# A change to a kernel

A Trainium2 kernel in raw Bass. Each change is traced through the code before it is run; then its result is given, and at the end why.

## The inputs

From the reference program:

~~~python
kernel_name = 'mk_flamingo_gated_d1_seqx_r2_65f1e9'
~~~

The reference program's inputs, by name, type and shape:

~~~text
x: float32 [8, 512, 512]
ctx_1024: float32 [8, 512, 512]
g_xattn: float32 [1]
g_ffn: float32 [1]
L0_xattn_w_igate: float32 [4, 1536]
L0_xattn_b_igate: float32 [4]
L0_xattn_w_fgate: float32 [4, 1536]
L0_xattn_b_fgate: float32 [4]
L0_xattn_ln_weight: float32 [512]
L0_ffn_Wg: float32 [8, 512]
L0_ffn_W1: float32 [8, 512, 2048]
L0_ffn_b1: float32 [8, 2048]
L0_ffn_W2: float32 [8, 2048, 512]
L0_ffn_b2: float32 [8, 512]
~~~

## The kernel

This version passes the check below. Parts that the changes do not touch are left out, as marked.

~~~python
from contextlib import ExitStack
import concourse.bass as bass
from concourse import mybir
F32 = mybir.dt.float32
F32R = mybir.dt.float32r
I32 = mybir.dt.int32
BF16 = mybir.dt.bfloat16
ALU = mybir.AluOpType
ACT = mybir.ActivationFunctionType
AX = mybir.AxisListType
P = 128
B, S, D = 8, 512, 512
NH = 4
DH = D // NH
ST = S // P
KT = D // P
E = 8
HID = 2048
HT = HID // P
TOK = B * S
TT = TOK // P
TOPK = 2
CAP = int(round(TOPK * TOK * 1.05 / E))
HI = -(-CAP // P)
RT = 2 * -(-CAP // (2 * HI))
CT = 3
NC = HI // CT
CW = CT * RT
assert HI == CT * NC and CW <= 512 and CAP <= HI * RT
PAD = P
NQ = TOPK * TT
LN_EPS = 1e-5
NORM_EPS = 1e-6
SCORE_SCALE = float(DH) ** -0.5
VW = DH + 2
GR = 2 * NH
# ... lines 37 to 43 stand in the diff
class Chain:
    def __init__(self, engine, signal, turn=0, per_turn=0):
        self.engine, self.sem, self.turn, self.per_turn, self.n = engine, signal, turn, per_turn, 0
# ... lines 47 to 52 left out
def build(nc, x, ctx_in, g_xattn, g_ffn, w_ig, b_ig, w_fg, b_fg, ln_w, w_router, w1, b1, w2, b2, out):
    x_rows = x.rearrange("b (t p) d -> b p t d", p=P)
    ctx_rows = ctx_in.rearrange("b (t p) (h c) -> b t p h c", p=P, h=NH)
    xn_dram = nc.dram_tensor("xn_rows", (TOK + PAD, D), F32, kind="Internal").ap()
    prob_dram = nc.dram_tensor("prob_rows", (TOK + PAD, E), F32, kind="Internal").ap()
    maxima_dram = nc.dram_tensor("maxima_rows", (B, NH * S), F32, kind="Internal").ap()
    out_rows = out[0:TOK, :].rearrange("(b t p) d -> b p t d", b=B, p=P)
    xn_rows = xn_dram[0:TOK, :].rearrange("(b t p) d -> b p t d", b=B, p=P)
    stack = ExitStack()
    with stack:
        def sb(name, shape, dt=F32, where=stack):
            return where.enter_context(nc.sbuf_tensor(name, shape, dt))
        def sem(name):
            return stack.enter_context(nc.semaphore(name))
        PS = stack.enter_context(nc.psum_tensor("PS", [P, 8, 512], F32))
        ident = sb("ident", [P, P])
        b1_all = sb("b1_all", [P, E * HT])
        slot_row = sb("slot_row", [P, E * HI], I32)
# ... lines 71 to 74 left out
        a_mem = ExitStack()
        ones = sb("ones", [P, S], F32, a_mem)
        iota_e = sb("iota_e", [P, E], F32, a_mem)
        iota_p = sb("iota_p", [P, P], F32, a_mem)
        token = sb("token", [P, NQ], F32, a_mem)
        slot_at = sb("slot_at", [P, E * HI], F32, a_mem)
# ... lines 81 to 85 left out
        chosen = sb("chosen", [P, TT, TOPK, E], BF16, a_mem)
        picked = sb("picked", [P, TT // 2, TOPK, E], F32, a_mem)
        carry = sb("carry", [P, TOPK * E], F32, a_mem)
# ... lines 89 to 96 stand in the diff
        tanh_x = sb("tanh_x", [P, 1], F32, a_mem)
        wrouter = sb("wrouter", [P, KT, QUAD], F32, a_mem)
        wgate = sb("wgate", [P, 2 * KT, QUAD], F32, a_mem)
        fold = sb("fold", [P, GR], F32, a_mem)
        g_rows = sb("g_rows", [P, S], F32, a_mem)
        gvec = sb("gvec", [P, D], F32, a_mem)
# ... lines 103 to 112 left out
        small = [sb(f"small{k}", [P, 10, ST * NH], F32, a_mem) for k in range(3)]
        heads = [sb(f"heads{p}", [P, ST, NH, VW], F32, a_mem) for p in range(2)]
        x_back = [sb(f"x_back{p}", [P, ST, D], F32, a_mem) for p in range(2)]
        xn = sb("xn", [P, ST, D], F32, a_mem)
        xnT = sb("xnT", [P, KT, S], F32, a_mem)
        x_front = sb("x_front", [P, ST, D], F32, a_mem)
        qn = sb("qn", [P, ST, D], F32, a_mem)
# ... lines 120 to 141 left out
        w_hi = sb("w_hi", [P, HT, 2 * D], F32R)
        w_lo = sb("w_lo", [P, HT, 2 * D], F32R)
# ... lines 144 to 159 left out
        back_turned = sem("back_turned")
# ... lines 161 to 185 left out
        xn_made = sem("xn_made")
# ... lines 187 to 189 left out
        xn_stored = sem("xn_stored")
# ... lines 191 to 200 left out
        choice_made = sem("choice_made")
        ranks_made = sem("ranks_made")
        carry_made = sem("carry_made")
# ... lines 204 to 210 stand in the diff
        w_upper = sem("w_upper")
        w_ready = sem("w_ready")
        row_in = [sem(f"row_in{i}") for i in range(3)]
# ... lines 214 to 229 left out
        V, A, G, T = nc.vector, nc.scalar, nc.gpsimd, nc.tensor
        N_CONST = 9
        TURN, GATE, SCORE, HEAD = 0, 2, 3, 6
        places = PS[:, HEAD:HEAD + 2, :].rearrange("p b (s c) -> p (b s) c", s=2)
        head_ps = places[:, :, 0:VW]
        gates_ps = PS[:, GATE, 0:ST * GR].rearrange("p (t g) -> p t g", t=ST)
        sums_ps = PS[:, GATE, 32:32 + ST * NH].rearrange("p (t h) -> p t h", t=ST)
        max_ps = PS[:, GATE, 64:64 + ST * NH].rearrange("p (t h) -> p t h", t=ST)
        logit_ps = PS[:, TURN + 1, 0:ST * E].rearrange("p (t e) -> p t e", t=ST)
        def back_ps(t, spread):
            return PS[:, (GATE, SCORE, SCORE + 1, SCORE + 2)[t] if spread else GATE, :]
# ... lines 241 to 244 left out
        score_ps = [PS[:, SCORE, 0:S], PS[:, SCORE + 1, 0:S - P], PS[:, SCORE + 2, 0:S - 2 * P],
                    PS[:, SCORE + 1, S - P:S]]
        def near(b, step):
            return (b[0], b[1] + step)
        def at(b, each, more):
            return b[0] * (2 * each) + (b[1] * each + more)
        def at_own(b, each, more):
# ... lines 252 to 258 stand in the diff
        def rank_ps(g):
            n = (GROUPS[g][1] - GROUPS[g][0]) * ST
            return PS[:, RANKS[g], 0:(n + 1) * TOPK * E].rearrange("p (t c) -> p t c", c=TOPK * E)
        def in_slot(b, n):
            return isinstance(b[0], int) and b[1] == n
        def there(b):
            return not isinstance(b[0], int) or 0 <= b[1] < B
        YB, HB, XB = 0, 3, 6
        STEPS = NC * HT
        TURN_AT = {c * HT + 7 + 2 * t: CT * c + t for c in range(NC) for t in range(CT)}
        AHEAD = 2
        def turns_of(n, last):
            m = TURN_AT.get(n)
            return [] if m is None or (last and m >= HI - CT) else [m]
# ... lines 273 to 275 left out
        from_start = [rows_free, y_taken, y_ready, x1_made, xn_made, *x1_stored, back_turned, back_copied, logits_made, logits_copied]
# ... lines 277 to 279 left out
        def wait_past(eng, signal, value):
            if not isinstance(value, int) or value > 0:
                eng.wait_ge(signal, value)
        def wait_apart(eng, signal, value):
            if isinstance(value, int):
                return wait_past(eng, signal, value)
            eng.wait_ge(signal, value)
            eng.sem_inc(passed, 1)
        def wait_step(eng, e, n):
            c, j = divmod(n, HT)
            if j == HT - 1:
                eng.wait_ge(y_tile, e * HI + CT * (c + 1))
            else:
                eng.wait_ge(y_step, e * (NC * (HT - 1)) + (c * (HT - 1) + j + 1))
        def w_at(j):
            return HT - 1 - j
        def raw_w1(j):
            return raw[:, (j // 2) % 2, 0:2 * D].rearrange("p (k c) -> p k c", k=KT)[:, :, (j % 2) * P:(j % 2 + 1) * P]
        def raw_w2(j):
            return raw[:, (j // 2) % 2, (2 + j % 2) * D:(3 + j % 2) * D]
        block = stack.enter_context(nc.Block())
        @block.sync
        def _(sp):
# ... lines 303 to 310 left out
            def load_back(b):
                p = b[1] % 2
                wait_apart(sp, xn_made, START + at(b, 1, -1))
                wait_apart(sp, x1_stored[p], START + at_own(b, 16, 0))
                sp.dma_start(x_back[p][:, :, :], x_rows[number(b)]).then_inc(x_back_in[p], 16)
# ... lines 316 to 324 left out
            def store_x1(b):
                p = b[1] % 2
                wait_apart(sp, x1_made, START + at(b, 1, 1))
                sp.dma_start(out_rows[number(b)], x_back[p][:, :, :]).then_inc(x1_stored[p], 16)
            def store_xn(b):
                wait_apart(sp, xn_made, START + at(b, 1, 1))
                sp.dma_start(xn_rows[number(b)], xn[:, :, :]).then_inc(xn_stored, 16)
# ... lines 332 to 351 left out
            sp.dma_start(xn_dram[TOK:TOK + PAD, :], zeros[:, :]).then_inc(xn_stored, 16)
            sp.dma_start(out[TOK:TOK + PAD, :], zeros[:, :]).then_inc(pad_stored, 16)
            sp.dma_start(prob_dram[TOK:TOK + PAD, :], zeros[:, 0:E]).then_inc(prob_stored, 16)
            for b in range(-1, 2):
                slot((0, b))
            with sp.Fori(0, (B - 4) // 2) as i:
                slot((i, 2))
                slot((i, 3))
            for b in range(B - 2, B):
                slot((0, b))
            def load_weights(e, g, wait):
                if wait is not None:
                    wait_apart(sp, w_ready, wait)
                sp.dma_start(raw[:, g % 2, 0:2 * D].rearrange("p (k c) -> p k c", k=KT),
                             w1[e].rearrange("(k p) n -> p k n", p=P)[:, :, 2 * g * P:(2 * g + 2) * P]).then_inc(raw_in[g % 2], 16)
                sp.dma_start(raw[:, g % 2, 2 * D:4 * D].rearrange("p (j n) -> p j n", j=2),
                             w2[e, 2 * g * P:(2 * g + 2) * P, :].rearrange("(j p) n -> p j n", p=P)).then_inc(raw_in[g % 2], 16)
            store_x1(near(LAST_BATCH, -1))
# ... lines 370 to 380 stand in the diff
                wait_apart(sp, y_taken, START + e * HI)
                sp.dma_start(b2_row[:, :], b2[e].partition_broadcast(P)).then_inc(b2_in, 16)
            with sp.Fori(0, E - 1) as e:
                load_b2(e)
                for g in range(HT // 2):
                    load_weights(e + 1, g, e * HT + (HT + 2 * (g - 1)))
            load_b2(E - 1)
            sp.wait_ge(y_added, 16 * HI * E)
            for p in range(2):
                sp.wait_ge(x1_stored[p], START + 16 * (B // 2))
            sp.wait_ge(pad_stored, 16)
            sp.wait_ge(xn_stored, 16 * (B + 1))
# ... lines 393 to 395 left out
        def _(pool):
            for s in from_start:
                pool.sem_inc(s, START)
            G.memset(zeros[:, :], 0.0).then_inc(pool_const, 1)
            G.memset(ones[:, :], 1.0).then_inc(pool_const, 1)
            pool.wait_ge(pool_const, 2)
            G.affine_select(out=ident[:, :], in_=ones[:, 0:P], compare_op=ALU.is_equal, fill=0.0, base=0,
# ... lines 403 to 433 left out
            with pool.Fori(0, (B - 4) // 2) as i:
                slot((i, 2))
                slot((i, 3))
            for b in range(B - 2, B):
                slot((0, b))
            def first_rests(tiles):
                for j in tiles:
                    pool.wait_ge(w_upper, j + 1)
                    G.tensor_tensor(w_lo[:, w_at(j), 0:D].rearrange("p (k c) -> p k c", k=KT), raw_w1(j),
# ... lines 443 to 449 stand in the diff
                pool.wait_ge(x1_stored[p], START + 16 * (B // 2))
            pool.wait_ge(pad_stored, 16)
            pool.wait_ge(const_in, 16 * N_CONST)
# ... lines 453 to 458 left out
            def add_rows(e, u, ordered=True):
                wait_apart(pool, y_ready, START + e * HI + (u + 1))
                if u > 0 and ordered:
                    wait_apart(pool, y_added, e * (16 * HI) + 16 * u)
# ... lines 463 to 465 left out
            def gather_prob(rows, c, t):
                G.indirect_dma_start(out=slot_prob[0:RT, c, t, :], out_offset=None, in_=prob_dram[:, :],
                                     in_offset=bass.IndirectOffsetOnAxis(ap=rows[0:RT, :], axis=0)
# ... lines 469 to 474 stand in the diff
                for ring in range(CT):
                    wait_apart(pool, row_in[ring], e * (16 * NC) + 16)
                G.tensor_copy(rows_turn[:, 0:turns], slot_row[:, bass.ds(e * HI + CT, turns)]).then_inc(turn_rows_copied, 1)
                wait_apart(pool, turn_rows_copied, e + 1)
                for c in range(NC):
                    if c < NC - 1 or not last:
                        for m in range(CT * c, CT * c + CT):
                            gather(rows_turn[:, m:m + 1], m % CT, e * HI + (m + 1))
                        if first and c == 0:
                            first_rests(LATER)
# ... lines 485 to 491 left out
                wait_apart(pool, y_added, e * (16 * HI) + 16 * HI)
                pool.sem_inc(rows_free, 1)
            expert(0, False, first=True)
# ... lines 495 to 498 left out
        def _(pe):
# ... lines 500 to 505 left out
            T.transpose(PS[:, SCORE + 2, 0:P], bload[:, :], ident[:, :]).then_inc(weights_turned, 1)
            def turn_front(b, pos):
# ... lines 508 to 513 left out
                if pos == 1 and b[1] >= 3:
                    pe.wait_ge(logits_copied, START + at(b, 1, -3))
# ... lines 516 to 519 left out
            def gate_products(b):
# ... lines 521 to 523 left out
                if b[1] >= 2:
                    pe.wait_ge(back_copied, START + at(b, 4, -8))
# ... lines 526 to 542 left out
            def turn_gates(b):
                pe.wait_ge(cols_made, at(b, 1, 1))
                for t in range(ST):
                    ins = T.transpose(PS[0:NH, GATE, t * P:(t + 1) * P], cols[b[1] % 2][:, t, :], ident[:, :])
                ins.then_inc(rows_made, 1)
            def turn_maxima(b):
                wait_apart(pe, max_made, at(b, 1, 1))
                for t in range(ST):
                    ins = T.transpose(max_ps[:, t, :], g_max[:, t * P:(t + 1) * P], ident[0:NH, 0:NH])
                ins.then_inc(max_turned, 1)
            def scores(b, h):
                p = b[1] % 2
                for place, t in enumerate(SCORE_ORDER):
                    wait_past(pe, scored, at(b, 16, 4 * h + READ[place]))
                    T.matmul(score_ps[t], kT[p][:, h, t * P:(t + 1) * P], qT[p][:, h, t * P:S],
                             start=True, stop=True).then_inc(scores_made, 1)
            def outputs(b, h):
                p = b[1] % 2
                wait_past(pe, head_copied, at(b, 4, h))
                for s in range(ST):
                    pe.wait_ge(scored, at(b, 16, 4 * h + NEEDED[s]))
                    for t in range(s + 1):
                        ins = T.matmul(head_ps[:, s, 0:DH + 1], decay[h % 2][:, t, s * P:(s + 1) * P],
                                       vs[p][:, t, h, 0:DH + 1], start=(t == 0), stop=(t == s))
                ins.then_inc(head_summed, 1)
# ... lines 568 to 574 stand in the diff
                    pe.wait_ge(back_copied, START + at(b, 4, t))
                for k in range(KT):
                    ins = T.transpose(back_ps(t, spread)[:, k * P:(k + 1) * P], xn[:, t, k * P:(k + 1) * P], ident[:, :])
                ins.then_inc(back_turned, 1)
            def router_products(b):
                pe.wait_ge(back_copied, START + at(b, 4, 4))
                pe.wait_ge(front_copied, min(b[1] + 4, B) * 8 if isinstance(b[0], int) else at(b, 8, 32))
                pe.wait_ge(logits_copied, START + at(b, 1, 0))
                for k in range(KT):
                    ins = T.matmul(PS[k * QUAD:(k + 1) * QUAD, TURN + 1, :], wrouter[:, k, :], xnT[:, k, :], start=True, stop=True)
                ins.then_inc(router_summed, 1)
            def turn_logits(b):
                wait_apart(pe, router_copied, at(b, 1, 1))
                for t in range(ST):
                    ins = T.matmul(logit_ps[:, t, :], logit_rows[:, t * P:(t + 1) * P], fold[:, :], start=True, stop=True)
                ins.then_inc(logits_made, 1)
            def ranks(g):
                t0, n = GROUPS[g][0] * ST, (GROUPS[g][1] - GROUPS[g][0]) * ST
                pe.wait_ge(choice_made, g + 1)
                pe.wait_ge(front_copied, 8 * B)
                if g > 0:
                    pe.wait_ge(head_copied, NH * B)
                pe.wait_ge(carry_made, g + 1)
                before = carry[:, :].rearrange("p (o c) -> p o c", o=1).to_broadcast([P, n + 1, TOPK * E])
                T.matmul(rank_ps(g), ident[:, :], before, start=True, stop=False)
                picks = chosen[:, :, :, :].rearrange("p t k e -> p t (k e)")
                T.matmul(rank_ps(g)[:, 0:n, :], upper_b[:, :], picks[:, t0:t0 + n, :], start=False, stop=False)
                for t in range(n):
# ... lines 603 to 617 stand in the diff
                when(b, scores, 0)
                when(front, turn_front, 3)
                when(last, turn_back, 0, spread)
                when(front, turn_front, 4)
                when(front, turn_front, 5)
                when(last, turn_back, 1, spread)
                when(front, turn_front, 6)
                when(front, turn_front, 7)
# ... lines 626 to 640 stand in the diff
                    ranks(0)
                when(b, scores, 2)
                when(front, gate_sums)
                when(ahead, turn_front, 0)
# ... lines 645 to 653 stand in the diff
                when(ahead, turn_front, 2)
            slot((0, -2))
            pe.wait_ge(consts_ready, 1)
            for b in range(-1, 2):
                slot((0, b))
            with pe.Fori(0, (B - 4) // 2) as i:
                slot((i, 2))
# ... lines 661 to 669 stand in the diff
                    wait_apart(pe, x_ready, copied)
                for k in range(KT):
                    ins = T.transpose(PS[:, XB + bank, k * P:k * P + RT], gathered[0:RT, t, k * P:(k + 1) * P], ident[0:RT, 0:RT])
# ... lines 673 to 676 left out
            def first_layer(e, n):
                c, j = n // HT % NC, n % HT
                if j == 0:
                    pe.wait_ge(x_ready, e * HI + CT * (n // HT + 1))
                if n // HT % NC == 0:
                    pe.wait_ge(w_ready, e * HT + (n // STEPS * HT + j + 1))
                if n >= 3:
                    pe.wait_ge(h_upper, e * STEPS + (n - 2))
                for k in range(KT):
                    for a, (w, v) in enumerate(((w_hi, x_hi), (w_hi, x_lo), (w_lo, x_hi))):
                        ins = T.matmul(PS[:, HB + n % 3, 0:CW], w[:, w_at(j), k * P:(k + 1) * P], v[:, c, k, :],
                                       start=(k == 0 and a == 0), stop=(k == KT - 1 and a == 2))
                ins.then_inc(h_summed, 1)
            def expert(e, last):
                def second_layer(n):
                    c, j = divmod(n, HT)
                    pe.wait_ge(h_split, e * STEPS + (n + 1))
                    for t in range(CT):
                        if j == 0:
                            pe.wait_ge(y_taken, START + e * HI + (CT * (c - 1) + t + 1))
# ... lines 697 to 715 left out
        def _(act):
            def seed(kind, b, chain):
# ... lines 718 to 720 left out
                A.activation(small[kind][:, 3, 0:n], small[kind][:, 3, 0:n], ACT.Exp, scale=-0.5).then_inc(seed_made[kind], 1)
            def copy_front(b, pos):
# ... lines 723 to 726 left out
                A.copy(dst, PS[:, TURN + pos % 2, :].rearrange("p (k c) -> p k c", k=KT)).then_inc(front_copied, 1)
            def softplus(b, chain):
                act.wait_ge(abs_made, at(b, 1, 1))
                chain(A.activation(g_t[:, :], g_t[:, :], ACT.Exp, scale=-1.0))
                A.activation(g_t[:, :], g_t[:, :], ACT.Ln, bias=1.0).then_inc(softplus_made, 1)
            def exp_top(b):
                act.wait_ge(top_made, at(b, 1, 1))
                wait_past(act, x1_made, START + at(b, 1, -1))
                A.activation(expneg[b[1] % 2][:, :, :], top_log[b[1] % 2][:, :, :], ACT.Exp, scale=-1.0).then_inc(expneg_made, 1)
            def exponentials(b, h):
# ... lines 737 to 741 left out
                for t in range(ST):
                    ins = A.activation(decay[h % 2][:, t, t * P:S], maxima[p][:, h, t * P:S], ACT.Exp,
                                       bias=cols[p][:, t, h:h + 1], scale=-1.0)
                ins.then_inc(decay_made, 1)
            def copy_head(b, h):
                act.wait_ge(head_summed, at(b, 4, h + 1))
                A.copy(heads[b[1] % 2][:, :, h, 0:DH + 1], head_ps[:, :, 0:DH + 1]).then_inc(head_copied, 1)
            def copy_back(b, t, spread):
                act.wait_ge(back_turned, START + at(b, 4, t + 1))
                if t == 0:
                    act.wait_ge(logits_made, START + at(b, 1, 0))
                A.copy(xnT[:, :, t * P:(t + 1) * P], back_ps(t, spread).rearrange("p (k c) -> p k c", k=KT)).then_inc(back_copied, 1)
            def copy_router(b):
                act.wait_ge(router_summed, at(b, 1, 1))
                act.wait_ge(logits_made, START + at(b, 1, 0))
                A.copy(logit_rows[:, :], PS[:, TURN + 1, :]).then_inc(router_copied, 1)
            def copy_gates(b):
                act.wait_ge(gates_made, at(b, 1, 1))
                A.copy(g_rows[:, :], PS[:, GATE, :]).then_inc(gates_copied, 1)
            def normalise_heads(b, half):
                act.wait_ge(scales_made, at(b, 1, 1))
                hs = heads[b[1] % 2]
                for t in range(half * ST // 2, (half + 1) * ST // 2):
                    for h in range(NH):
                        k = t * NH + h
                        ins = A.activation(hs[:, t, h, 0:DH], hs[:, t, h, 0:DH], ACT.Identity,
                                           bias=small[1][:, 8, k:k + 1], scale=small[1][:, 9, k:k + 1])
                ins.then_inc(heads_normed, 1)
# ... lines 770 to 775 stand in the diff
                when(front, copy_front, 5)
                when(last, copy_back, 1, False)
                when(front, copy_front, 6)
                when(front, copy_front, 7)
                when(last, copy_back, 2, False)
                when(b, exponentials, 1)
                when(back, seed_heads, chain)
                when(last, copy_back, 3, False)
                when(ahead, seed_front, chain)
                when(b, copy_head, 0)
# ... lines 786 to 791 stand in the diff
                when(back, normalise_heads, 1)
                when(b, exponentials, 3)
                when(b, copy_head, 2)
# ... lines 795 to 800 left out
            def seed_front(b, chain):
                seed(0, b, chain)
            def seed_heads(b, chain):
# ... lines 804 to 809 stand in the diff
            act.wait_ge(const_in, 16 * N_CONST)
            A.activation(tanh_x[:, :], tanh_x[:, :], ACT.Tanh)
            A.activation(tanh_f[:, :], tanh_f[:, :], ACT.Tanh).then_inc(tanh_made, 1)
            A.preload_act_table_set("natural_log_exp_and_others")
            for pos in range(3):
                copy_front((0, 0), pos)
            for b in range(-1, 2):
                slot((0, b), fixed)
            with act.Fori(0, (B - 4) // 2) as i:
# ... lines 819 to 822 left out
            for b in range(B - 2, B):
                slot((0, b), fixed)
            def upper_x(c, t, bank, turned):
                act.wait_ge(rows_turned, turned)
                A.copy(x_hi[:, c, :, t * RT:(t + 1) * RT],
                       PS[:, XB + bank, :].rearrange("p (k c) -> p k c", k=KT)[:, :, 0:RT]).then_inc(x_upper, 1)
            def upper_w(j, raw_arrived, free=None):
# ... lines 830 to 834 left out
                A.copy(w_hi[:, w_at(j), 0:D].rearrange("p (k c) -> p k c", k=KT), raw_w1(j))
                A.copy(w_hi[:, w_at(j), D:2 * D], raw_w2(j)).then_inc(w_upper, 1)
            def first_w(tiles):
# ... lines 838 to 861 stand in the diff
            for t in range(CT):
                upper_x(0, t, t % 2, t + 1)
            def hidden(e, n):
                if n % STEPS == 0:
                    if n > 0:
                        act.wait_ge(h_upper, e * STEPS + n)
                    A.copy(b1_now[:, :], b1_all[:, bass.ds(e * HT + n // STEPS * HT, HT)]).then_inc(b1_copied, 1)
# ... lines 869 to 872 left out
                A.activation(h_raw[:, n % 3, :], PS[:, HB + n % 3, 0:CW], ACT.Gelu, bias=b1_now[:, n % HT:n % HT + 1])
                A.activation(h_hi[:, n % 3, :], PS[:, HB + n % 3, 0:CW], ACT.Gelu,
                             bias=b1_now[:, n % HT:n % HT + 1]).then_inc(h_upper, 1)
            def expert(e, last, first=False):
                def next_w(j):
                    upper_w(j, e * 128 + (128 + 32 * (j // 4 + 1)), (e, STEPS - HT + j))
                for n in range(AHEAD, STEPS if last else STEPS + AHEAD):
                    hidden(e, n)
                    if first and n - AHEAD < len(LATER):
                        first_w(LATER[n - AHEAD:n - AHEAD + 1])
                    for m in turns_of(n - AHEAD, last):
                        upper_x(*x_place(m), (m + 1) % 2, e * HI + (CT + m + 1))
# ... lines 885 to 895 left out
        def _(dve):
            link = Chain(dve, v_setup)
            V_SLOT = 23
            def newton(kind, b, n, chain):
                v, y, w = (small[kind][:, k, 0:n] for k in (2, 3, 4))
                dve.wait_ge(seed_made[kind], at(b, 1, 1))
                chain(V.scalar_tensor_tensor(w, v, -0.5, y, ALU.mult, ALU.mult))
                chain(V.tensor_tensor(w, w, y, ALU.mult))
                chain(V.scalar_tensor_tensor(y, w, 1.5, y, ALU.add, ALU.mult))
            def row_stats(kind, src, chain):
# ... lines 906 to 908 left out
                dve.sem_inc(passed, 1)
# ... lines 910 to 913 left out
                V.tensor_scalar(small[kind][:, 2, 0:ST], small[kind][:, 1, 0:ST], LN_EPS, None, ALU.add).then_inc(var_made[kind], 1)
# ... lines 915 to 925 left out
            def gates_first(b, chain):
                dve.wait_ge(gates_turned, at(b, 1, 1))
                bias = gate_bias[:, :].rearrange("p (o g) -> p o g", o=1).to_broadcast([P, ST, GR])
                chain(V.tensor_tensor(g_pre[:, :, :], gates_ps, bias, ALU.add))
                f = g_pre[:, :, 0:NH]
                V.scalar_tensor_tensor(g_t[:, :, :], f, -1.0, f, ALU.mult, ALU.max).then_inc(abs_made, 1)
# ... lines 932 to 935 left out
            def gate_columns(b):
# ... lines 937 to 939 left out
                V.tensor_tensor(cols[b[1] % 2][:, :, :], g_pre[:, :, NH:GR], sums_ps, ALU.subtract).then_inc(cols_made, 1)
            def gate_maxima(b):
                dve.wait_ge(rows_made, at(b, 1, 1))
                wait_past(dve, max_out, at(b, 16, 0))
                V.tensor_tensor_scan(g_max[:, :], ones[0:NH, :], PS[0:NH, GATE, :], LOWEST, ALU.mult, ALU.max).then_inc(max_made, 1)
# ... lines 945 to 949 left out
            def weigh(b, h):
                dve.wait_ge(decay_masked, at(b, 4, h + 1))
                for place, t in enumerate(SCORE_ORDER):
                    dve.wait_ge(scores_made, at(b, 16, 4 * h + MADE[place]))
                    d = decay[h % 2][:, t, t * P:S]
                    V.scalar_tensor_tensor(d, score_ps[t], SCORE_SCALE, d, ALU.mult, ALU.mult).then_inc(scored, 1)
# ... lines 956 to 984 left out
            def back_norm(b, chain):
                newton(1, b, NHT, chain)
                chain(V.tensor_tensor(head_plane(9), head_plane(3), head_plane(5), ALU.mult))
                V.scalar_tensor_tensor(head_plane(8), head_plane(6), -1.0, head_plane(9), ALU.mult, ALU.mult).then_inc(scales_made, 1)
            def residual(b, half, chain):
# ... lines 990 to 996 left out
                for t in tiles:
                    mine = x_back[b[1] % 2][:, t, :].rearrange("p (h c) -> p h c", h=NH)
# ... lines 999 to 1001 left out
            def second_stats(b, chain):
                dve.wait_ge(x1_made, START + at(b, 1, 1))
                row_stats(2, x_back[b[1] % 2], chain)
            def second_norm(b, chain):
                newton(2, b, ST, chain)
                dve.wait_ge(back_turned, START + at(b, 4, 0))
                dve.wait_ge(xn_stored, at(b, 16, 16))
                for t in range(ST):
                    ins = normalise(2, t, xn, x_back[b[1] % 2])
                ins.then_inc(xn_made, 1)
            def copy_logits(b):
                dve.wait_ge(logits_made, START + at(b, 1, 1))
# ... lines 1014 to 1017 left out
            def select(g, chain):
                t0, n = GROUPS[g][0] * ST, (GROUPS[g][1] - GROUPS[g][0]) * ST
                dve.wait_ge(logits_copied, START + GROUPS[g][1])
                by_rank = rb[:, :, :].rearrange("p a (t k) -> p a t k", k=TOPK)
                first = iota_e[:, :].rearrange("p (o e) -> p o e", o=1).to_broadcast([P, n, E])
                mine, rest = work[:, 0, 0:n, :], work[:, 1, 0:n, :]
                for k in range(TOPK):
# ... lines 1025 to 1030 left out
                    chain(V.tensor_tensor(chosen[:, t0:t0 + n, k, :], first, over_e(place, n), ALU.is_equal))
                    if k == 0:
                        chain(V.scalar_tensor_tensor(rest, chosen[:, t0:t0 + n, 0, :], LOWEST, left, ALU.mult, ALU.add))
                dve.sem_inc(choice_made, 1)
                q0, q1 = TOPK * t0, TOPK * (t0 + n)
                V.tensor_scalar(rb[:, 2, q0:q1], rb[:, 1, q0:q1], -float(HI), float(E * HI), ALU.mult, ALU.add)
            def slots(g, chain):
                t0, n = GROUPS[g][0] * ST, (GROUPS[g][1] - GROUPS[g][0]) * ST
                q0, q1 = TOPK * t0, TOPK * (t0 + n)
                at_q = [rb[:, a, q0:q1] for a in range(8)]
                seconds = rb[:, 3, :].rearrange("p (t k) -> p t k", k=TOPK)[:, t0:t0 + n, 1]
                dve.wait_ge(ranks_made, g + 1)
                V.tensor_copy(carry[:, :], rank_ps(g)[:, n, :]).then_inc(carry_made, 1)
                chain(V.tensor_tensor(picked[:, 0:n, :, :].rearrange("p t k e -> p t (k e)"), rank_ps(g)[:, 0:n, :],
                                      chosen[:, t0:t0 + n, :, :].rearrange("p t k e -> p t (k e)"), ALU.mult))
                chain(V.tensor_reduce(at_q[3], picked[:, 0:n, :, :].rearrange("p t k e -> p (t k) e"), AX.X, ALU.add))
                chain(V.tensor_scalar(at_q[4], at_q[3], float(CAP), DROPPED, ALU.is_ge, ALU.mult))
                chain(V.tensor_tensor(at_q[3], at_q[3], at_q[4], ALU.add))
                chain(V.tensor_scalar(seconds, seconds, -1.0, float(CAP - 1), ALU.mult, ALU.add))
                chain(V.tensor_scalar(at_q[4], at_q[3], 1.0 / RT, 0.5 / RT - 0.5, ALU.mult, ALU.add))
                chain(V.tensor_scalar(at_q[4], at_q[4], ROUND, None, ALU.add))
                chain(V.tensor_scalar(at_q[4], at_q[4], -ROUND, None, ALU.add))
# ... lines 1053 to 1066 stand in the diff
                when(b, weigh, 0)
                when(back, back_stats, chain)
                when(ahead, front_stats, chain)
# ... lines 1070 to 1080 stand in the diff
                when(b, head_stats, 0)
                when(front, gate_logs)
                when(b, weigh, 2)
# ... lines 1084 to 1090 left out
                if in_slot(b, B - 2):
# ... lines 1092 to 1094 left out
                when(back, second_norm, chain)
            slot((0, -2), link)
            dve.wait_ge(weights_turned, 1)
            dve.wait_ge(pool_const, 4)
            link(V.tensor_copy(upper_b[:, :], upper[:, :]))
            link(V.tensor_copy(ones_b[:, :], ones[:, 0:P]))
            V.memset(carry[:, :], 0.0).then_inc(carry_made, 1)
            wt = PS[:, SCORE, 0:3 * KT * GR].rearrange("p (k g) -> p k g", g=GR)
            link(V.tensor_copy(wgate[:, :, 0:GR], wt[:, 0:2 * KT, :]))
            link(V.tensor_tensor(wgate[:, KT:2 * KT, 0:GR], wgate[:, KT:2 * KT, 0:GR], wt[:, 2 * KT:3 * KT, :], ALU.add))
            link(V.tensor_copy(wrouter[:, :, 0:E], PS[:, SCORE + 1, 0:KT * E].rearrange("p (k e) -> p k e", e=E)))
            link(V.tensor_reduce(fold[:, :], ident[:, :].rearrange("p (q g) -> p g q", q=P // QUAD)[:, 0:GR, :], AX.X, ALU.add))
            link(V.tensor_copy(b1_all[:, :], PS[:, SCORE + 2, 0:P]))
            dve.wait_ge(tanh_made, 1)
            link(V.tensor_scalar(gvec[:, :], gvec[:, :], 1.0, tanh_x[:, 0:1], ALU.add, ALU.mult))
            dve.sem_inc(consts_ready, 1)
            dve.wait_ge(consts_ready, 1)
            for b in range(-1, 2):
                slot((0, b), link)
            with dve.Fori(0, (B - 4) // 2) as i:
                chain = Chain(dve, v_chain, i, 2 * V_SLOT)
                slot((i, 2), chain)
                slot((i, 3), chain)
                chain.closed()
            for b in range(B - 2, B):
                slot((0, b), link)
# ... lines 1121 to 1145 stand in the diff
            dve.wait_ge(table_made, 1)
            link(V.tensor_reduce(soft[:, 0, :], logits[:, :, :], AX.X, ALU.max))
            V.tensor_tensor(logits[:, :, :], logits[:, :, :], over_e(soft[:, 0, :], TT), ALU.subtract).then_inc(b_sub, 1)
            dve.wait_ge(b_exp, 1)
            link(V.tensor_reduce(soft[:, 0, :], logits[:, :, :], AX.X, ALU.add))
# ... lines 1151 to 1162 stand in the diff
                                x_hi[:, c, :, t * RT:(t + 1) * RT].bitcast(F32), ALU.subtract).then_inc(x_ready, 1)
            for p in range(2):
                dve.wait_ge(x1_stored[p], START + 16 * (B // 2))
            dve.wait_ge(pad_stored, 16)
            dve.wait_ge(xn_stored, 16 * (B + 1))
            for t in range(CT):
                rest_of_x(0, t, t % 2, t + 1)
            def split_hidden(e, n):
                dve.wait_ge(h_upper, e * STEPS + (n + 1))
                V.tensor_tensor(h_lo[:, n % 3, :], h_raw[:, n % 3, :], h_hi[:, n % 3, :].bitcast(F32), ALU.subtract)\
                    .then_inc(h_split, 1)
            def expert(e, last):
                def take(c):
                    for t in range(CT):
                        u = CT * c + t
                        dve.wait_ge(y_tile, e * HI + (u + 1))
                        if u == 0:
                            dve.wait_ge(b2_in, e * 16 + 16)
                        if c == 0:
                            dve.wait_ge(rows_free, START + e)
                        else:
                            dve.wait_ge(y_added, e * (16 * HI) + 16 * (u - CT + 1))
                        V.tensor_tensor(y_out[0:RT, t, :], PS[0:RT, YB + t, :], b2_row[0:RT, :], ALU.add).then_inc(y_taken, 1)
                def weigh_rows(c):
# ... lines 1187 to 1190 left out
                    for t in range(CT):
                        u = CT * c + t
                        V.tensor_copy(rows_add[t][:, :], slot_row[:, bass.ds(e * HI + u, 1)])
                        dve.wait_ge(y_taken, START + e * HI + (u + 1))
                        V.tensor_scalar(y_out[0:RT, t, :], y_out[0:RT, t, :], weight_now[0:RT, u:u + 1], None,
                                        ALU.mult).then_inc(y_ready, 1)
# ... lines 1197 to 1235 left out
~~~

## The check

Each version is built for the chip and then run in the instruction-level simulator with its race detector on. The run must end, and the outputs must be finite and agree with the reference within bounds. A version can fail by a data race, a semaphore race, a deadlock, NaN or inf, wrong values, a read of memory that it has not written, or a refusal by the build. The simulator fills memory that was never written with NaN and refuses most reads of bytes that still belong to an earlier tile.

## Change 1, to the kernel above

~~~diff
--- before.py
+++ after.py
@@ -37,7 +37,7 @@
 QUAD = 32
 DROPPED = 1000.0 * RT
 LOWEST = -3.0e38
-RING = 8
+PACK, RING = 4, 4
 GROUPS = ((0, 4), (4, 7), (7, 8))
 ROUND = 1.5 * 2 ** 23
 START = 3
@@ -89,8 +89,8 @@
         rb = sb("rb", [P, 8, NQ], F32, a_mem)
         second = sb("second", [P, E * HI], F32, a_mem)
         filled = sb("filled", [P, E * HI], F32, a_mem)
-        one_lo = sb("one_lo", [P, RING, P], F32, a_mem)
-        one_hi = sb("one_hi", [P, RING, E * HI], F32, a_mem)
+        one_lo = sb("one_lo", [P, RING, PACK, P], F32, a_mem)
+        one_hi = sb("one_hi", [P, RING, PACK, E * HI], F32, a_mem)
         zeros = sb("zeros", [P, D], F32, a_mem)
         gate_bias = sb("gate_bias", [P, GR], F32, a_mem)
         not_after = sb("not_after", [P, P], F32, a_mem)
@@ -204,7 +204,11 @@
         prob_made = sem("prob_made")
         prob_stored = sem("prob_stored")
         prob_in = [sem(f"prob_in{c}") for c in range(NC)]
-        onehot_made = sem("onehot_made")
+        placed = sem("placed")
+        high_made = sem("high_made")
+        low_made = sem("low_made")
+        x1_scaled = sem("x1_scaled")
+        last_normed = sem("last_normed")
         onehot_used = sem("onehot_used")
         table_made = sem("table_made")
         raw_in = [sem(f"raw_in{i}") for i in range(2)]
@@ -252,7 +256,7 @@
             return b[0] * each + (b[1] // 2 * each + more)
         def number(b):
             return b[0] * 2 + b[1]
-        EARLY, SOON, LATER = range(0, 6), range(6, 10), range(10, HT)
+        EARLY, SOON, LATER = range(0, 2), range(2, 4), range(4, HT)
         LAST_BATCH = (0, B - 1)
         TABLE, RANKS = 0, (0, 6, 7)
         SECOND = E * HI
@@ -370,11 +374,11 @@
             load_back(LAST_BATCH)
             store_xn(near(LAST_BATCH, -1))
             for g in range(HT // 2):
-                if g == HT // 4:
+                if g == 2:
                     store_x1(LAST_BATCH)
                     store_xn(LAST_BATCH)
                 load_weights(0, g, None if g < 2 else 2 * (g - 1))
-                if g == 5:
+                if g == 3:
                     sp.wait_ge(prob_made, 1)
                     sp.dma_start(prob_dram[0:TOK, :].rearrange("(t p) e -> p t e", p=P), logits[:, :, :]).then_inc(prob_stored, 16)
             def load_b2(e):
@@ -443,7 +447,6 @@
                                     w_hi[:, w_at(j), 0:D].bitcast(F32).rearrange("p (k c) -> p k c", k=KT), ALU.subtract)
                     G.tensor_tensor(w_lo[:, w_at(j), D:2 * D], raw_w2(j), w_hi[:, w_at(j), D:2 * D].bitcast(F32), ALU.subtract)\
                         .then_inc(w_ready, 1)
-            first_rests(EARLY)
             pool.wait_ge(table_made, 1)
             pool.wait_ge(xn_stored, 16 * (B + 1))
             for p in range(2):
@@ -469,6 +472,7 @@
                                      ).then_inc(prob_in[c], 16)
             for t in range(CT):
                 gather(slot_row[:, t:t + 1], t, None)
+            pool.wait_ge(w_ready, len(EARLY))
             first_rests(SOON)
             def expert(e, last, first=False):
                 turns = HI - CT if last else HI
@@ -568,7 +572,10 @@
             def columns_before(b, more):
                 return min(b[1] + more, B) if isinstance(b[0], int) else at(b, 1, more)
             def turn_back(b, t, spread):
-                pe.wait_ge(xn_made, START + at(b, 1, 1))
+                if in_slot(b, B - 1):
+                    pe.wait_ge(last_normed, t + 1)
+                else:
+                    pe.wait_ge(xn_made, START + at(b, 1, 1))
                 if t == 0:
                     pe.wait_ge(top_made, columns_before(b, 3))
                 if t == 0 or not spread:
@@ -603,15 +610,18 @@
                     above = picks[:, t0 + t:t0 + t + 1, :].to_broadcast([P, n - t, TOPK * E])
                     ins = T.matmul(rank_ps(g)[:, t + 1:n + 1, :], ones_b[:, :], above, start=False, stop=(t == n - 1))
                 ins.then_inc(ranks_made, 1)
-            def tables(q0, q1):
-                if q0 == 0:
-                    pe.wait_ge(onehot_made, 1)
-                    T.matmul(PS[:, TABLE, 0:2 * SECOND], ident[:, :], zeros[:, 0:2 * SECOND], start=True, stop=False)
-                for q in range(q0, q1):
-                    k = q % TOPK
-                    pe.wait_ge(onehot_made, q + 1)
-                    T.matmul(PS[:, TABLE, k * SECOND:(k + 1) * SECOND], one_lo[:, q % RING, :], one_hi[:, q % RING, :],
-                             start=False, stop=(q == NQ - 1)).then_inc(onehot_used, 1)
+            def tables(first, end):
+                for g in range(first, end):
+                    pe.wait_ge(high_made, g + 1)
+                    pe.wait_ge(low_made, g + 1)
+                    if g == 0:
+                        T.matmul(PS[:, TABLE, 0:2 * SECOND], ident[:, :], zeros[:, 0:2 * SECOND], start=True, stop=False)
+                    for i in range(PACK):
+                        q = PACK * g + i
+                        k = q % TOPK
+                        ins = T.matmul(PS[:, TABLE, k * SECOND:(k + 1) * SECOND], one_lo[:, g % RING, i, :], one_hi[:, g % RING, i, :],
+                                       start=False, stop=(q == NQ - 1))
+                    ins.then_inc(onehot_used, 1)
             def slot(b):
                 ahead, front, last = near(b, 2), near(b, 1), near(b, -2)
                 spread = not there(b)
@@ -626,15 +636,13 @@
                 when(last, turn_back, 2, spread)
                 when(b, outputs, 0)
                 when(last, turn_back, 3, spread)
-                if in_slot(b, B):
-                    tables(16, 28)
                 if in_slot(b, B + 1):
                     ranks(1)
                 when(b, scores, 1)
                 when(front, gate_products)
                 when(b, outputs, 1)
                 if in_slot(b, B - 1):
-                    tables(0, 8)
+                    tables(0, 2)
                 when(front, fold_gates)
                 when(last, router_products)
                 if in_slot(b, B - 2):
@@ -645,9 +653,11 @@
                 when(front, turn_gates)
                 when(b, outputs, 2)
                 if in_slot(b, B - 1):
-                    tables(8, 16)
+                    tables(2, 4)
                 when(b, scores, 3)
                 when(last, turn_logits)
+                if in_slot(b, B):
+                    tables(4, 8)
                 when(b, outputs, 3)
                 when(front, turn_maxima)
                 when(ahead, turn_front, 1)
@@ -661,9 +671,9 @@
                 slot((i, 3))
             for b in range(B - 2, B + 2):
                 slot((0, b))
-            tables(28, 56)
+            tables(8, 12)
             ranks(2)
-            tables(56, NQ)
+            tables(12, NQ // PACK)
             def turn_rows(t, bank, landed, copied):
                 wait_apart(pe, row_in[t], landed)
                 if copied is not None:
@@ -770,6 +780,8 @@
             def slot(b, chain):
                 ahead, front, back, last = near(b, 2), near(b, 1), near(b, -1), near(b, -2)
                 when(b, exponentials, 0)
+                if in_slot(b, B - 1):
+                    lows(0, 2)
                 when(last, copy_back, 0, False)
                 when(front, copy_front, 3)
                 when(front, copy_front, 4)
@@ -786,6 +798,8 @@
                 when(back, normalise_heads, 0)
                 when(front, copy_gates)
                 when(b, exponentials, 2)
+                if in_slot(b, B - 1):
+                    lows(2, 4)
                 when(b, copy_head, 1)
                 when(last, copy_router)
                 when(front, softplus, chain)
@@ -804,6 +818,17 @@
                 seed(1, b, chain)
             def seed_x1(b, chain):
                 seed(2, b, chain)
+            def lows(first, end):
+                for g in range(first, end):
+                    act.wait_ge(placed, 1 if g < 8 else 2 if g < 14 else 3)
+                    if g >= RING:
+                        act.wait_ge(onehot_used, g - RING + 1)
+                    for i in range(PACK):
+                        q = PACK * g + i
+                        ins = A.activation(one_lo[:, g % RING, i, :], iota_p[:, :], ACT.Abs, bias=rb[:, 5, q:q + 1], scale=-1.0)
+                    fixed(ins)
+                    pack = one_lo[:, g % RING, :, :].rearrange("p i c -> p (i c)")
+                    A.activation(pack, pack, ACT.Relu, bias=1.0, scale=-1.0).then_inc(low_made, 1)
             fixed = Chain(act, a_setup)
             A.preload_act_table_set("natural_log_exp_and_others")
             seed_front((0, 0), fixed)
@@ -838,24 +863,41 @@
                 for j in tiles:
                     upper_w(j, 32 * (j // 4 + 1))
             act.wait_ge(head_summed, NH * B)
-            for t in range(ST):
+            for t in range(2):
                 copy_back(near(LAST_BATCH, -1), t, True)
             seed(1, LAST_BATCH, fixed)
+            for t in range(2, ST):
+                copy_back(near(LAST_BATCH, -1), t, True)
             normalise_heads(LAST_BATCH, 0)
             normalise_heads(LAST_BATCH, 1)
             copy_router(near(LAST_BATCH, -1))
-            first_w(EARLY[:4])
+            lows(4, 8)
             seed(2, LAST_BATCH, fixed)
-            for t in range(ST):
-                copy_back(LAST_BATCH, t, True)
-            first_w(EARLY[4:])
+            def normalise_last(t):
+                A.activation(xn[:, t, :], x_back[LAST_BATCH[1] % 2][:, t, :], ACT.Identity, bias=small[2][:, 5, t:t + 1],
+                             scale=small[2][:, 3, t:t + 1]).then_inc(last_normed, 1)
+            act.wait_ge(x1_scaled, 1)
+            act.wait_ge(back_turned, START + at(LAST_BATCH, 4, 0))
+            act.wait_ge(xn_stored, at(LAST_BATCH, 16, 16))
+            normalise_last(0)
+            normalise_last(1)
+            copy_back(LAST_BATCH, 0, True)
+            normalise_last(2)
+            copy_back(LAST_BATCH, 1, True)
+            normalise_last(3)
+            copy_back(LAST_BATCH, 2, True)
+            copy_back(LAST_BATCH, 3, True)
+            act.wait_ge(last_normed, ST)
+            act.sem_inc(xn_made, 1)
             copy_router(LAST_BATCH)
-            first_w(SOON[:2])
+            first_w(EARLY)
+            lows(8, 14)
+            lows(14, NQ // PACK)
+            first_w(SOON)
             for p in range(2):
                 act.wait_ge(x1_stored[p], START + 16 * (B // 2))
             act.wait_ge(pad_stored, 16)
             act.wait_ge(xn_stored, 16 * (B + 1))
-            first_w(SOON[2:])
             act.wait_ge(b_sub, 1)
             A.activation(logits[:, :, :], logits[:, :, :], ACT.Exp).then_inc(b_exp, 1)
             act.wait_ge(table_made, 1)
@@ -1053,14 +1095,17 @@
                 chain(V.scalar_tensor_tensor(at_q[5], at_q[4], -float(RT), at_q[3], ALU.mult, ALU.add))
                 V.tensor_tensor(at_q[4], at_q[4], at_q[2], ALU.add)
                 chain(V.tensor_tensor(at_q[6], token[:, q0:q1], at_q[5], ALU.subtract))
-            def onehots(q0, q1):
-                for q in range(q0, q1):
-                    if q >= RING:
-                        dve.wait_ge(onehot_used, q - RING + 1)
-                    V.tensor_scalar(one_hi[:, q % RING, :], iota_p[:, 0:E * HI], rb[:, 4, q:q + 1], rb[:, 6, q:q + 1],
-                                    ALU.is_equal, ALU.mult)
-                    V.tensor_scalar(one_lo[:, q % RING, :], iota_p[:, :], rb[:, 5, q:q + 1], None,
-                                    ALU.is_equal).then_inc(onehot_made, 1)
+                dve.sem_inc(placed, 1)
+            def highs(first, end, chain):
+                for g in range(first, end):
+                    if g >= RING:
+                        dve.wait_ge(onehot_used, g - RING + 1)
+                    mine = one_hi[:, g % RING, :, :]
+                    where, value = (rb[:, a, PACK * g:PACK * (g + 1)].rearrange("p (i o) -> p i o", o=1).to_broadcast([P, PACK, E * HI])
+                                    for a in (4, 6))
+                    each = iota_p[:, 0:E * HI].rearrange("p (o c) -> p o c", o=1).to_broadcast([P, PACK, E * HI])
+                    chain(V.tensor_tensor(mine, each, where, ALU.is_equal))
+                    V.tensor_tensor(mine, mine, value, ALU.mult).then_inc(high_made, 1)
             def slot(b, chain):
                 ahead, front, back, last = near(b, 2), near(b, 1), near(b, -1), near(b, -2)
                 when(back, head_stats, LAST_STATS)
@@ -1070,11 +1115,11 @@
                 if in_slot(b, B - 2):
                     select(0, chain)
                 if in_slot(b, B - 1):
-                    onehots(0, 8)
+                    highs(0, 2, chain)
                 when(back, back_norm, chain)
                 when(b, weigh, 1)
                 if in_slot(b, B - 1):
-                    onehots(8, 16)
+                    highs(2, 4, chain)
                 when(ahead, front_norm, chain)
                 when(back, residual, 0, chain)
                 when(front, gates_first, chain)
@@ -1121,25 +1166,32 @@
             head_stats(LAST_BATCH, LAST_STATS)
             back_stats(LAST_BATCH, link)
             back_norm(LAST_BATCH, link)
-            onehots(16, 28)
+            highs(4, 8, link)
             residual(LAST_BATCH, 0, link)
             residual(LAST_BATCH, 1, link)
             copy_logits(near(LAST_BATCH, -1))
             second_stats(LAST_BATCH, link)
-            second_norm(LAST_BATCH, link)
+            newton(2, LAST_BATCH, ST, link)
+            V.scalar_tensor_tensor(small[2][:, 5, 0:ST], small[2][:, 0, 0:ST], -1.0, small[2][:, 3, 0:ST],
+                                   ALU.mult, ALU.mult).then_inc(x1_scaled, 1)
             select(1, link)
-            onehots(28, 32)
             slots(1, link)
-            onehots(32, 56)
+            highs(8, 14, link)
             copy_logits(LAST_BATCH)
             select(2, link)
             slots(2, link)
+            def rest_of_w(j, count):
+                dve.wait_ge(w_upper, count)
+                V.tensor_tensor(w_lo[:, w_at(j), 0:D].rearrange("p (k c) -> p k c", k=KT), raw_w1(j),
+                                w_hi[:, w_at(j), 0:D].bitcast(F32).rearrange("p (k c) -> p k c", k=KT), ALU.subtract)
+                V.tensor_tensor(w_lo[:, w_at(j), D:2 * D], raw_w2(j), w_hi[:, w_at(j), D:2 * D].bitcast(F32), ALU.subtract)\
+                    .then_inc(w_ready, 1)
             taken = carry[:, 0:E].rearrange("p (e o) -> p e o", o=1).to_broadcast([P, E, HI])
             dve.wait_ge(carry_made, 4)
             V.tensor_tensor(filled[:, :].rearrange("p (e h) -> p e h", e=E), slot_at[:, :].rearrange("p (e h) -> p e h", e=E),
                             taken, ALU.is_ge)
-            onehots(56, NQ)
-            dve.wait_ge(onehot_used, NQ)
+            highs(14, NQ // PACK, link)
+            dve.wait_ge(onehot_used, NQ // PACK)
             link(V.tensor_tensor(second[:, :], PS[:, TABLE, SECOND:2 * SECOND], filled[:, :], ALU.mult))
             link(V.scalar_tensor_tensor(second[:, :], second[:, :], pad_row[:, 0:1], PS[:, TABLE, 0:SECOND], ALU.add, ALU.add))
             V.tensor_copy(slot_row[:, :], second[:, :]).then_inc(table_made, 1)
@@ -1151,12 +1203,8 @@
             link(V.reciprocal(soft[:, 1, :], soft[:, 0, :]))
             V.scalar_tensor_tensor(logits[:, :, :], logits[:, :, :], tanh_f[:, 0:1], over_e(soft[:, 1, :], TT),
                                    ALU.mult, ALU.mult).then_inc(prob_made, 1)
-            def rest_of_w(j, count):
-                dve.wait_ge(w_upper, count)
-                V.tensor_tensor(w_lo[:, w_at(j), 0:D].rearrange("p (k c) -> p k c", k=KT), raw_w1(j),
-                                w_hi[:, w_at(j), 0:D].bitcast(F32).rearrange("p (k c) -> p k c", k=KT), ALU.subtract)
-                V.tensor_tensor(w_lo[:, w_at(j), D:2 * D], raw_w2(j), w_hi[:, w_at(j), D:2 * D].bitcast(F32), ALU.subtract)\
-                    .then_inc(w_ready, 1)
+            for j in EARLY:
+                rest_of_w(j, j + 1)
             def rest_of_x(c, t, bank, count):
                 dve.wait_ge(x_upper, count)
                 V.tensor_tensor(x_lo[:, c, :, t * RT:(t + 1) * RT], PS[:, XB + bank, :].rearrange("p (k c) -> p k c", k=KT)[:, :, 0:RT],
~~~

### Trace

1. The diff in order.
- `RING = 8` becomes `PACK, RING = 4, 4`. `one_lo` becomes [P,4,4,128] and `one_hi` [P,4,4,72] (HI = 9, E*HI = 72, RT = 120, NQ = 64).
- Semaphores `placed`, `high_made`, `low_made`, `x1_scaled`, `last_normed` replace `onehot_made`.
- EARLY/SOON/LATER become tiles 0-1, 2-3, 4-15.
- SP: last stores move to g==2, the prob store to g==3.
- Pool: `first_rests(EARLY)` goes, and a wait on `w_ready` 2 comes.
- PE: `turn_back` of batch 7 waits on `last_normed`; `tables` counts packs (bank 0).
- ACT: `lows`, a new tail, and the last batch's `xn`.
- DVE: `highs`, `placed`, the plane-5 bias of `small[2]`, `rest_of_w` for EARLY.

2. Space and overlay. `one_lo` grows 4096 to 8192 bytes and `one_hi` 2304 to 4608, so later `a_mem` tensors shift up by 6400 bytes. Lines 120-141 are left out, so the total cannot be formed. Does the shift put a live buffer under an early weight tile? A tile is 4096 bytes of `w_hi`, with tile j at 15-j. Before, indices 15..8 of `w_hi` were written ahead of the store waits, and 15..10 of `w_lo` by Pool. A live buffer below index 8 rises by 1.56 tiles, to below 9.56; below 10 it rises to below 11.56. The new early writes are `w_hi` 15..12, with `w_lo` 15,14 behind ACT's store waits, through `b_exp`, and 13,12 behind Pool's. These lie above both, if the overlay is the simple stack the names suggest. They are also issued later than before, after `copy_router(LAST_BATCH)`. The printed lines show no collision.

3. Pack arithmetic. Groups cover token tiles 0-15, 16-27, 28-31, so q ends at 32, 56, 64 and packs end at 8, 14, 16. `1 if g < 8 else 2 if g < 14 else 3` agrees. Pack 0 has q 0..3, pack 7 q 28..31, pack 15 q 60..63. `stop=(q == NQ - 1)` fires at g=15, i=3. DVE waits `onehot_used` for 16, with one increment per pack.

4. Is `placed` early? It follows `chain(V.tensor_tensor(at_q[6], ...))`. The unchained `at_q[4]` add precedes that on a strict FIFO engine, and the old `onehots` read plane 4 from the same point. Line 47-52, the body of Chain, is left out; its use as an increment with a wait is consistent throughout. Plane 5 was chained before. The read is covered.

5. Values. `lows` computes Abs(rb5 - iota), then Relu(1 - that). rb5 is an integer after the ROUND step, so this is exactly 1 on equality and 0 elsewhere. `fixed(ins)` separates the two passes; the first three Abs outputs precede the fourth on the FIFO. The Trainium skill, in its page "ScalarE: Activation LUTs", says relu and abs are in every table set, so the preloaded set serves. `highs` uses three-dimensional broadcast inputs in SBUF, writes is_equal, chains, and multiplies in place by rb6: the same product as before.

6. WAR on the ring. Pack 4 waits `onehot_used` 1, pack 8 waits 5, pack 15 waits 12, in both producers. PE increments on the last of four matmuls, which complete in order. PE waits both `high_made` and `low_made` g+1. The zero matmul with start=True now follows these waits at g=0; they imply `placed` 1, hence DVE's finished reads of `rank_ps(0)` in bank 0. No front transposes remain in slot 7, so bank 0 is PE's alone.

7. Slot 7 cycle? ACT `lows(0, 2)` waits `placed` 1. The call to slots(0) is left out (1092-1094), apparently in DVE slot 6; it needs PE `ranks(0)`, in PE slot 6. Nothing there needs ACT slot 7. PE `tables(0, 2)` follows outputs 1; its producers sit after exponentials 0 and weigh 0. `tables(2, 4)` follows outputs 2; `lows(2, 4)` sits after exponentials 2 and `highs(2, 4)` after weigh 1.

8. Tail cycle? PE slot 8: turn_back(6), router, logits(6), `tables(4, 8)`. ACT: copies of 6, `seed(1)`, heads, router copy 6, `lows(4, 8)`. DVE: back_norm, `highs(4, 8)` waiting used 1..4, from slot 7. DVE `copy_logits(6)` needs turn_logits(6), issued before the tables. PE slot 9 needs `last_normed`, then `ranks(1)` needs `select(1)`, which needs nothing newer. `highs(12)` waits used 9: PE `tables(8, 12)` pack 8 needs `lows(8)`, which ACT reaches after router copy 7 and `first_w(EARLY)`. `select(2)` follows logits 7; `ranks(2)` comes after pack 11, whose highs came earlier. Packs 14, 15 wait used 11, 12, both already made. The tail runs through.

9. Last `xn`. ACT waits `x1_scaled`, raised by the DVE op writing plane 5, behind the residual and newton. It also waits `back_turned` START+28 and `xn_stored` 128, the two waits that `second_norm` had for the old readers. Plane 5 is within ten planes, and kind 2's printed uses are 0..4. The formula is x*rstd - mean*rstd, provided plane 0 is the mean (the stats body is left out). ACT's own reads of plane 5 and 3 are ordered. PE reads tile t after `last_normed` t+1. Copy 0 sits after normalise 1 and waits PE's transpose 0, which needs only `last_normed` 1. With spread, the four transposes use four banks, and t=0 waits `back_copied` START+28.

10. Is `xn_made` 11 a mix that could meet a wait wrongly? ACT's increment follows `last_normed` 4, which is behind DVE's seventh through `x1_scaled`. No waiter for 10 can be met by it. SP's store waits 11, so it sees all four tiles.

11. Weights. SP loads groups 0, 1 freely, then stores batch 7, then group 2 waits `w_ready` 2. Could this close a loop with prob? DVE gives `prob_made`, then tiles 0, 1. `b_exp` needs ACT past `xn_stored` 144, which SP's stores supply before any w_ready wait. Pool waits 2 before tiles 2, 3, so group 3 waiting 4 is met. Then SP stores prob, already made. `w_ready` increments go DVE, then Pool, ordered by Pool's wait.

12. LATER has 12 tiles. ACT does tile 4+i after hidden(2+i); hidden(4) needs tile 4, done after hidden(2); hidden(15) needs tile 15, done after hidden(13). Group 7 waits 12, tiles up to 11, and serves tile 14. Pool reaches the rests after gathers needing `rows_turned` 3, made before the expert. The turns at steps 7, 9, 11 use gathers issued before the rests. Raw buffer reuse stays behind both readers, ACT through `w_upper` and the rest through `w_ready`.

13. Names: `rest_of_w` is defined before both uses. `lows` and `fixed` exist before the first slot call.

14. Forecast: no certain fault stands. The riskiest new access is ACT writing `xn` for the last batch, closed by `act.wait_ge(xn_stored, at(LAST_BATCH, 16, 16))` with the `back_turned` wait. Remaining doubt is the unseen overlay and space after the 6400-byte shift, where a race or a build refusal would come first.

Verdict before the run: it passes the check (chance of passing: 79 in 100).

### Result

The version passed the check. It also gave the right result on a Trainium2 chip.

## Why change 1 passed

A near version deadlocked:

~~~text
DeadlockException: Deadlock detected!
simulate(): machine quiescent with 28 timeline(s) still parked — deadlock:
  core 0 I-2612: parked on SemWait { wait: SyncWait { sync_type: semaphore, id: 182, ant_name: Some("row_in0"), wait_mode: sem_ge_imm, wait_value: Some(16), wait_reg: None }, receive_overhead_ns: 29 }
  core 0 I-296: parked on SemWait { wait: SyncWait { sync_type: semaphore, id: 181, ant_name: Some("w_ready"), wait_mode: sem_ge_imm, wait_value: Some(2), wait_reg: None }, receive_overhead_ns: 0 }
[cut]
~~~

From that version to this one:

~~~diff
--- before.py
+++ after.py
@@ -375,9 +375,9 @@
             store_xn(near(LAST_BATCH, -1))
             for g in range(HT // 2):
-                if g == HT // 4:
+                if g == 2:
                     store_x1(LAST_BATCH)
                     store_xn(LAST_BATCH)
                 load_weights(0, g, None if g < 2 else 2 * (g - 1))
-                if g == 5:
+                if g == 3:
                     sp.wait_ge(prob_made, 1)
                     sp.dma_start(prob_dram[0:TOK, :].rearrange("(t p) e -> p t e", p=P), logits[:, :, :]).then_inc(prob_stored, 16)
~~~

The place most easily broken is a loop through the last stores. SP issues in order, and `load_weights(0, 2, 2)` waits `w_ready` 2. This change moves the rests of tiles 0 and 1 to DVE, in `for j in EARLY:` after `prob_made`. DVE reaches that only past `b_exp`, and ACT reaches the Exp behind it only past `act.wait_ge(xn_stored, 16 * (B + 1))`, that is 144, and the `x1_stored` waits. The last increments of those come from `store_x1(LAST_BATCH)` and `store_xn(LAST_BATCH)`. The code decides: the stores must precede the first wait on `w_ready`, and `if g == 2:` puts them there.

In the near version they stand at `HT // 4`, which is g = 4. SP parks at g = 2 first, the stores are never issued, and the loop closes. The message shows I-296 parked on `w_ready` 2, likely SP. I-2612, on `row_in0` 16, likely waits for a gather that Pool never issues, since Pool waits `xn_stored` 144 too.

In the kernel before the change, Pool's `first_rests(EARLY)` ran ahead of its store waits and could supply tiles 0 to 5, so stores at g = 4, behind a wait for 4, were safe. The move of the prob store from g = 5 to g = 3 was not run alone.

The trace in hindsight. The forecast was right. Step 11 decided it: it followed SP's g = 2 wait through DVE's `prob_made`, ACT's `b_exp` and `xn_stored` 144 back to the stores placed ahead of it. Step 2 rested on the left-out overlay of `a_mem` under the weights, on a guess of a simple stack; the pass settles for the simulator that its check found no fault there or in the space. Steps 4, 7 and 9 leaned on the unseen Chain body, the place of the `slots(0)` call and the unseen stats body; the right result in both runs agrees with all three.

To carry over. When work that feeds a semaphore moves to an engine that first waits for stores, check on the storing queue that those stores are issued before its first wait on that semaphore.
